# A change to a kernel

A Trainium2 kernel in raw Bass. Each change is traced through the code before it is run; then its result is given, and at the end why.

## The inputs

From the reference program:

~~~python
kernel_name = 'mk_hybrid_d2_jaxref_r8_b9fbe5'
~~~

The reference program's inputs, by name, type and shape:

~~~text
L0_attn_a_x: float32 [16, 256, 128]
L0_attn_a_ln_w: float32 [128]
L0_attn_a_ln_b: float32 [128]
L0_attn_a_w_qkv: float32 [128, 192]
L0_attn_a_w_out: float32 [64, 128]
L0_attn_b_Wg: float32 [128, 128]
L0_attn_b_Wc: float32 [128, 128]
L0_attn_b_w1: float32 [128, 128]
L0_attn_b_w2: float32 [128, 128]
L0_attn_b_w3: float32 [128, 128]
L0_attn_b_ln_w: float32 [128]
L0_attn_b_ffn_w: float32 [128]
L0_ffn_router_w: float32 [160, 128]
L0_ffn_expert_bias: float32 [160]
L0_ffn_w_gate: float32 [160, 64, 128]
L0_ffn_w_down: float32 [160, 128, 64]
L0_ffn_w_gate_shared: float32 [64, 128]
L0_ffn_w_down_shared: float32 [128, 64]
L1_attn_a_W_in: float32 [128, 512]
L1_attn_a_b_in: float32 [512]
L1_attn_a_conv_w: float32 [256, 1, 4]
L1_attn_a_conv_b: float32 [256]
L1_attn_a_A: float32 [256, 16]
L1_attn_a_C: float32 [256, 16]
L1_attn_a_Dp: float32 [256]
L1_attn_a_W_out: float32 [256, 128]
L1_attn_a_b_out: float32 [128]
L1_attn_b_wq: float32 [128, 128]
L1_attn_b_wk: float32 [128, 128]
L1_attn_b_wv: float32 [128, 128]
L1_attn_b_wo: float32 [128, 128]
L1_ffn_W_r: float32 [128, 128]
L1_ffn_W_k: float32 [128, 128]
L1_ffn_W_v: float32 [128, 128]
L1_ffn_mu_r: float32 [128]
L1_ffn_mu_k: float32 [128]
~~~

## The kernel

This version passes the check below. Parts that the changes do not touch are left out, as marked.

~~~python
from contextlib import ExitStack
import concourse.bass as bass
from concourse import mybir
F32 = mybir.dt.float32
BF16 = mybir.dt.bfloat16
I32 = mybir.dt.int32
ACT = mybir.ActivationFunctionType
ALU = mybir.AluOpType
AX = mybir.AxisListType
P = 128
D = 128
SEQ = 256
# ... lines 13 to 22 left out
HROWS = 64
NEG = -1.0e30
START = 2
class Signal:
    def __init__(self, nc, ctx, name, per=1, steps=STEPS, start=START):
        self.sem = ctx.enter_context(nc.semaphore(name))
        self.per, self.steps, self.start = per, steps, start
    def at(self, run, i, c=None):
        return i * self.per + (self.start + run * self.steps * self.per + (self.per if c is None else c))
# ... lines 32 to 36 left out
def program(nc, a):
    ctx = ExitStack()
    with ctx:
# ... lines 40 to 42 left out
        def signal(name, per=1, steps=STEPS, start=START):
            s = Signal(nc, ctx, name, per, steps, start)
            signals.append(s)
            return s
        def semaphore(name):
            return ctx.enter_context(nc.semaphore(name))
        psum = ctx.enter_context(nc.psum_tensor("psum", [P, 8, 512], F32))
        X = sb("X", [P, TILES, D])
        ident = sb("ident", [P, P])
# ... lines 52 to 66 left out
        def view(shape, dt=F32, at=None):
            n = 1
            for k in shape[1:]:
                n *= k
            words = n if dt in (F32, I32) else (n + 1) // 2
            o = used[0] if at is None else at
            used[0] = o + words
            assert used[0] <= ARENA, used[0]
            v = arena[0:shape[0], o:o + words]
            if dt != F32:
                v = v.bitcast(dt)
            if len(shape) > 2:
                names = [f"d{k}" for k in range(len(shape) - 1)]
                v = v.rearrange("p (" + " ".join(names) + ") -> p " + " ".join(names),
                                **{m: k for m, k in zip(names[1:], shape[2:])})
            return v
# ... lines 83 to 103 left out
        for t, n in ((ident, "ident"), (identb, "identb"), (mask_kq, "mask_kq"), (mask_qk, "mask_qk")):
# ... lines 105 to 116 left out
        def stand(eng):
            eng.sem_inc(stood, 1)
        def inverse_deviations(pool, i, r, second=None):
            pool.wait_ge(f_mv.sem, f_mv.at(r, i))
            stand(pool)
            scale, offset = (1.0, EPS) if second is None else (1.0 + second, EPS * second)
            pool.tensor_scalar(rstd[:], mv[:, :, 1], scale, offset, ALU.mult, ALU.add).then_inc(f_rstd.sem, 1)
            pool.wait_ge(f_rstd.sem, f_rstd.at(r, i, 1))
            stand(pool)
# ... lines 126 to 159 left out
        a_qt = signal("a_qt", 2, start=START + 2)
        a_kt = signal("a_kt", 2, start=START + 2)
        a_sc = signal("a_sc", 4, start=START + 4)
        a_exp = signal("a_exp", 4)
        a_av = signal("a_av", 4, start=START + 4)
# ... lines 165 to 168 left out
        def cos_vector(dve, layer):
# ... lines 170 to 172 left out
            def squares(s):
                dve.wait_ge(a_qkv.sem, a_qkv.at(0, s))
                dve.tensor_tensor(SQ, QKV[:, :, 0:128], QKV[:, :, 0:128], ALU.mult).then_inc(a_sq.sem, 1)
                dve.wait_ge(a_sq.sem, a_sq.at(0, s))
                dve.tensor_reduce(SS, SQ.rearrange("p t (h d) -> p t h d", d=DH), AX.X, ALU.add).then_inc(a_ss.sem, 1)
            def normal(s):
# ... lines 179 to 182 left out
                for k in range(2):
                    dve.tensor_tensor(
                        QN[:, k], QKV[:, :, 64 * k:64 * k + 64].rearrange("p t (h d) -> p t h d", d=DH),
                        RN[:, :, 8 * k:8 * k + 8].unsqueeze(3).broadcast_to([P, TPI, 8, DH]), ALU.mult).then_inc(link.sem, link.one())
# ... lines 187 to 197 left out
            def divide(i):
# ... lines 199 to 202 left out
                dve.tensor_tensor(OT, psum[:, 3, 0:256], REC, ALU.mult).then_inc(a_ot.sem, 1)
            def add(i):
                dve.wait_ge(a_y.sem, a_y.at(0, i))
                xs = X[:, bass.ds(i * TPI, TPI), :].rearrange("p t d -> p (t d)")
                dve.tensor_tensor(xs, psum[:, 0, :], xs, ALU.add).then_inc(a_x.sem, 1)
            def step(i, u, first=False, left=STEPS):
                if left >= 1:
                    normal(i + 1)
                if not first:
# ... lines 212 to 226 left out
            step(0, 0, first=True)
            step(1, 1)
            with dve.Fori(1, STEPS // 2 - 2) as i2:
# ... lines 230 to 246 left out
        def cos_scalar(act, layer):
# ... lines 248 to 297 left out
            with act.Fori(0, STEPS // 2 - 2) as i2:
# ... lines 299 to 302 left out
        def cos_gpsimd(pool, layer):
# ... lines 304 to 309 left out
            def values(s, u):
                pool.wait_ge(a_qkv.sem, a_qkv.at(0, s))
                pool.wait_ge(a_av.sem, a_av.before(0, s - 1))
                stand(pool)
# ... lines 314 to 321 left out
            with pool.Fori(0, STEPS // 2 - 2) as i2:
# ... lines 323 to 336 left out
        def head_scores(pe, bank, kt, qt, k):
            pe.matmul(psum[:, bank, 0:256], kt[0:k, 0:128], qt[0:k, :], start=True, stop=False, skip_group_check=True)
            pe.matmul(psum[:, bank, 256:384], kt[0:k, 128:256], qt[0:k, 128:256], start=False, stop=False, skip_group_check=True)
        def mask_scores(pe, bank):
            v = psum[:, bank, :].rearrange("p (a q) -> p a q", q=256)[:, :, 0:128]
            return pe.matmul(v, identb[:], mask_kq[:].unsqueeze(1).broadcast_to([P, 2, P]), start=False, stop=True, skip_group_check=True)
        def weigh_values(pe, n, vp, pr, between=None):
            for half in range(2):
                for kt in range(2):
                    if between is not None and half + kt:
                        between()
                    for r in range(4):
                        lo, hi = (0, 256) if kt == 0 else (128, 256)
                        mm = pe.matmul(psum[32 * r:32 * r + 32, 3, 256 * half + lo:256 * half + hi],
# ... lines 351 to 353 left out
                                       skip_group_check=True, tile_position=(0, 32 * r))
            return mm
        def cos_tensor(pe, layer):
            pe.wait_ge(constants, 17)
            def project(s):
# ... lines 359 to 361 left out
                for j in range(TPI):
                    mm = pe.matmul(psum[:, 1 + j // 2, 192 * (j % 2):192 * (j % 2) + 192], XT[:, P * j:P * j + P],
                                   w_qkv[:], start=True, stop=True, skip_group_check=True)
# ... lines 365 to 379 left out
            def scores(i, u, n):
# ... lines 381 to 384 left out
                for r in range(4):
                    b, h = r // 2, n + 4 * (r % 2)
                    c, lo = h // 2, HROWS * (h % 2)
                    head_scores(pe, 4 + r, KT[lo:lo + HROWS, u, b, c], QT[lo:lo + HROWS, u, b, c], SPLIT)
# ... lines 389 to 397 left out
            def output(i):
                pe.wait_ge(a_ot.sem, a_ot.at(0, i))
                for b in range(2):
                    for t in range(2):
                        mm = pe.matmul(psum[:, 0, P * (2 * b + t):P * (2 * b + t) + P], OT[:, P * t:P * t + P],
                                       w_out[:, b, :], start=True, stop=True, skip_group_check=True)
                mm.then_inc(a_y.sem, 1)
            def step(i, u, first=False, left=STEPS):
                scores(i, u, 0)
                scores(i, u, 1)
                if not first:
# ... lines 409 to 432 left out
            step(0, 0, first=True)
            step(1, 1)
            with pe.Fori(1, STEPS // 2 - 2) as i2:
# ... lines 436 to 452 left out
        def front_stats(dve, i, r):
            link = Order(f_link, r, i)
            for j in range(TPI):
                dve.bn_stats(stats[:, j, :], X[:, bass.ds(i * TPI + j, 1), :].rearrange("p a d -> p (a d)")).then_inc(link.sem, link.one())
            dve.wait_ge(link.sem, link.so_far())
            stand(dve)
# ... lines 459 to 464 left out
        def front_scale(dve, i, r, saved=None, saved_run=0):
# ... lines 466 to 469 left out
            for j in range(TPI):
                dve.tensor_scalar(XN[:, j, :], X[:, bass.ds(i * TPI + j, 1), :].rearrange("p a d -> p (a d)"),
                                  mv[:, j, 0:1], rstd[:, j:j + 1], ALU.subtract, ALU.mult).then_inc(f_xn.sem, 1)
# ... lines 473 to 475 left out
        def front_tensor(pe, i, r):
            pe.wait_ge(f_xn.sem, f_xn.at(r, i))
            pe.wait_ge(f_xt.sem, f_xt.before(r, i))
            for j in range(TPI):
                mm = pe.transpose(psum[:, 0, P * j:P * j + P], XN[:, j, :], ident[:])
# ... lines 481 to 509 left out
        def glru_vector(dve, layer):
# ... lines 511 to 517 left out
            def step(i, left=STEPS):
# ... lines 519 to 523 left out
                dve.tensor_tensor(BETA, psum[:, 2, :], BETA, ALU.mult).then_inc(link.sem, link.one())
                dve.wait_ge(link.sem, link.so_far())
                dve.wait_ge(g_y.sem, g_y.before(0, i))
                stand(dve)
                for b in range(2):
                    s = slice(SEQ * b, SEQ * b + SEQ)
                    dve.tensor_tensor_scan(HX[:, s], KEEP[:, s], BETA[:, s], 0.0, ALU.mult, ALU.add).then_inc(g_hx.sem, 1)
# ... lines 531 to 534 left out
                dve.scalar_tensor_tensor(HN, HX, ffn_w[:, 0:1], RMS, ALU.mult, ALU.mult).then_inc(g_hn.sem, 1)
                sums(1)
                dve.wait_ge(g_sig.sem, g_sig.at(0, i))
                dve.tensor_tensor(GATE, psum[:, 4, :], GATE, ALU.mult).then_inc(link.sem, link.one())
                dve.wait_ge(link.sem, link.so_far())
                dve.tensor_tensor(GATE, psum[:, 5, :], GATE, ALU.mult).then_inc(g_gate.sem, 1)
# ... lines 541 to 544 left out
                xs = X[:, bass.ds(i * TPI, TPI), :].rearrange("p t d -> p (t d)")
# ... lines 546 to 550 left out
            with dve.Fori(0, STEPS - 2) as i:
# ... lines 552 to 554 left out
        def glru_scalar(act, layer):
            r = front_run(layer)
            with act.Fori(0, STEPS) as i:
# ... lines 558 to 563 left out
                act.activation(BETA, psum[:, 1, :], ACT.Sigmoid).then_inc(g_beta.sem, 1)
                act.activation(KEEP, psum[:, 1, :], ACT.Sigmoid, scale=-1.0).then_inc(g_beta.sem, 1)
# ... lines 566 to 572 left out
                act.activation(GATE, psum[:, 4, :], ACT.Sigmoid).then_inc(g_sig.sem, 1)
# ... lines 574 to 576 left out
        def glru_tensor(pe, layer):
            r = front_run(layer)
            with pe.Fori(0, STEPS) as i:
# ... lines 580 to 590 left out
                for j in range(TPI):
                    s = slice(P * j, P * j + P)
                    pe.matmul(psum[:, 6, s], HX[:, s], ident[:], start=True, stop=False, skip_group_check=True)
                    mm = pe.matmul(psum[:, 6, s], GATE[:, s], w2_t[:], start=False, stop=True, skip_group_check=True)
# ... lines 595 to 613 left out
        def ffn_vector(dve, layer):
            r, run = front_run(layer), earlier(layer)
            dve.memset(XS[:, :, 0:1], 0.0).then_inc(h_zero, 1)
            dve.tensor_scalar(one_minus_mu[:], mu[:], -1.0, 1.0, ALU.mult, ALU.add).then_inc(h_zero, 1)
            def step(i, left=STEPS):
                last = left == 0
                link = Order(h_link, run, i)
                for m in range(2):
                    dve.wait_ge(h_prev.sem, h_prev.at(run, i, m + 1))
                    dve.scalar_tensor_tensor(MIX[:, m], XS[:, :, 1:SEQ + 1], mu[:, m:m + 1], MIX[:, m],
                                             ALU.mult, ALU.add).then_inc(h_mix.sem, 1)
# ... lines 625 to 631 left out
                dve.tensor_tensor(KK, KK, KK, ALU.mult).then_inc(h_k.sem, 1)
                dve.wait_ge(h_v.sem, h_v.at(run, i))
                dve.wait_ge(h_r.sem, h_r.at(run, i))
                dve.tensor_tensor(R_, psum[:, 3, :], R_, ALU.mult).then_inc(h_mul.sem, 1)
                dve.wait_ge(h_mul.sem, h_mul.at(run, i))
                xs = X[:, bass.ds(i * TPI, TPI), :].rearrange("p t d -> p (t d)")
# ... lines 638 to 641 left out
            with dve.Fori(0, STEPS - 2) as i:
# ... lines 643 to 647 left out
        def ffn_scalar(act, layer):
# ... lines 649 to 658 left out
            def step(i, last):
# ... lines 660 to 662 left out
                act.activation(R_, psum[:, 1, :], ACT.Sigmoid).then_inc(h_r.sem, 1)
# ... lines 664 to 669 left out
            with act.Fori(0, STEPS - 1) as i:
                step(i, False)
            step(STEPS - 1, True)
        def ffn_gpsimd(pool, layer):
            r, run = front_run(layer), earlier(layer)
            with pool.Fori(0, STEPS) as i:
                inverse_deviations(pool, i, r)
        def ffn_tensor(pe, layer):
# ... lines 678 to 694 left out
            with pe.Fori(0, STEPS - 1) as i:
# ... lines 696 to 733 left out
        def mamba_vector(dve, layer):
# ... lines 735 to 749 left out
            def convolve(i):
# ... lines 751 to 753 left out
                for k in range(TAPS):
                    if k:
                        dve.wait_ge(m_conv.sem, m_conv.at(0, i, 2 * k))
                    for e in range(E2):
                        if k == 0:
                            ins = dve.tensor_scalar(XCS[:, e], XP[:, e, :, 0:SEQ], conv_w[:, e, 0:1], conv_b[:, e:e + 1], ALU.mult, ALU.add)
                        else:
                            ins = dve.scalar_tensor_tensor(XCS[:, e], XP[:, e, :, k:k + SEQ], conv_w[:, e, k:k + 1], XCS[:, e], ALU.mult, ALU.add)
# ... lines 762 to 764 left out
            with dve.Fori(0, STEPS - 2) as i:
# ... lines 766 to 768 left out
            with dve.Fori(0, STEPS) as i:
# ... lines 770 to 772 left out
                for e in range(E2):
                    dve.scalar_tensor_tensor(ym(e), XC[:, e, bass.ds(i * W, W)], m_d[:, e:e + 1], psum[:, 1 + e, :], ALU.mult, ALU.add).then_inc(m_ym.sem, 1)
                for e in range(E2):
                    dve.wait_ge(m_ym.sem, m_ym.at(0, i, e + 1))
                    dve.tensor_tensor(ym(e), ym(e), Z[:, e, bass.ds(i * W, W)], ALU.mult).then_inc(m_ym.sem, 1)
                xt = X[:, bass.ds(i * TPI, TPI), :]
# ... lines 779 to 781 left out
                xs = X[:, bass.ds(i * TPI, TPI), :].rearrange("p t d -> p (t d)")
                dve.tensor_tensor(xs, psum[:, 3, :], xs, ALU.add).then_inc(m_x.sem, 1)
        m_xc = signal("m_xc")
        def mamba_scalar(act, layer):
            r = front_run(layer)
            act.wait_ge(m_zero, 1)
            def step(i):
# ... lines 789 to 797 left out
                for e in range(E2):
                    act.activation(Z[:, e, bass.ds(i * W, W)], psum[:, 1 + E2 + e, :], ACT.Sigmoid, bias=b_in[:, E2 + e:E2 + e + 1]).then_inc(m_xp.sem, 1)
                act.wait_ge(m_conv.sem, m_conv.at(0, i))
                act.activation(XC[:, :, bass.ds(i * W, W)], XCS.rearrange("p e b q -> p e (b q)"), ACT.Copy).then_inc(m_xc.sem, 1)
                act.wait_ge(m_u_ps.sem, m_u_ps.at(0, i))
                act.activation(U16[:, bass.ds(i * 2, 2), :], psum[0:STATE, 5, :].rearrange("p (b q) -> p b q", b=2), ACT.Copy).then_inc(m_u.sem, 1)
            def recur(g, first, last):
                for t in range(first, last):
# ... lines 806 to 811 left out
            with act.Fori(0, STEPS // 2) as i:
# ... lines 813 to 821 left out
        def mamba_sync(sp, layer):
            def spread(g):
                sp.wait_ge(m_u.sem, m_u.at(0, (g + 1) * STEPS // 2 - 1))
                if g:
                    sp.wait_ge(m_spread, 16 * HALF)
                for s in range(HALF):
                    sp.dma_start(U[STATE * s:STATE * s + STATE, g, :], U16[:, HALF * g + s, :]).then_inc(m_spread, 16)
            def collect(g):
                sp.wait_ge(m_h[g], SEQ)
                for s in range(HALF):
                    sp.dma_start(H16[:, HALF * g + s, :], H[STATE * s:STATE * s + STATE, g, :]).then_inc(m_gather, 16)
# ... lines 833 to 835 left out
            sp.wait_ge(m_gather, 16 * HALF)
            collect(1)
        def mamba_tensor(pe, layer):
            r = front_run(layer)
            with pe.Fori(0, STEPS) as i:
# ... lines 841 to 851 left out
            def output(i):
                pe.wait_ge(m_ym.sem, m_ym.before(0, i))
                for e in range(E2):
                    mm = pe.matmul(psum[:, 1 + e, :], m_ct[:, e, :], H16[:, bass.ds(i * 2, 2), :].rearrange("p b q -> p (b q)"), start=True, stop=True)
# ... lines 856 to 858 left out
                for j in range(TPI):
                    s = slice(P * j, P * j + P)
                    for e in range(E2):
                        mm = pe.matmul(psum[:, 3, s], YM[:, e, s], m_wo[:, e, :], start=(e == 0), stop=(e == E2 - 1), skip_group_check=True)
                mm.then_inc(m_out.sem, 1)
            for g in range(2):
                pe.wait_ge(m_gather, 16 * HALF * (g + 1))
                with pe.Fori(g * STEPS // 2, (g + 1) * STEPS // 2) as i:
# ... lines 867 to 899 left out
        r_qt = signal("r_qt", 8, start=START + 8)
        r_kt = signal("r_kt", 4, start=START + 4)
# ... lines 902 to 904 left out
        r_sc = signal("r_sc", 8, start=START + 8)
        r_exp = signal("r_exp", 8, start=START + 8)
        r_av = signal("r_av", 8, start=START + 8)
# ... lines 908 to 912 left out
        def rope_vector(dve, layer):
# ... lines 914 to 916 left out
            def turn(s):
                link = Order(r_link, 0, s)
                dve.wait_ge(r_qkv.sem, r_qkv.at(0, s))
                for k in range(2):
# ... lines 921 to 923 left out
                    dve.tensor_tensor(RT[:, k].rearrange("p t h (u d) -> p t (h u) d", u=2), x, c, ALU.mult).then_inc(link.sem, link.one())
                    for h in range(2):
                        sn = sin[:, h].unsqueeze(2).broadcast_to([P, TPI, NH, DH // 2])
                        dve.tensor_tensor(RU[:, k, :, :, 4 * h:4 * h + 4], xh[:, :, :, 1 - h, :], sn, ALU.mult).then_inc(link.sem, link.one())
# ... lines 928 to 954 left out
            def divide(i, b):
# ... lines 956 to 960 left out
                dve.tensor_tensor(OT2[:, b], psum[:, 3, 0:256], REC2, ALU.mult).then_inc(r_ot.sem, 1)
# ... lines 962 to 966 left out
            def add(i):
                dve.wait_ge(r_y.sem, r_y.at(0, i))
                xs = X[:, bass.ds(i * TPI, TPI), :].rearrange("p t d -> p (t d)")
                dve.tensor_tensor(xs, psum[:, 0, :], xs, ALU.add).then_inc(r_x.sem, 1)
            def step(i, u, first=False, left=STEPS):
                if left >= 1:
                    largest(i + 1, range(0, 8))
                if not first:
# ... lines 975 to 996 left out
            step(0, 0, first=True)
            step(1, 1)
            with dve.Fori(1, STEPS // 2 - 2) as i2:
# ... lines 1000 to 1005 left out
        def rope_scalar(act, layer):
# ... lines 1007 to 1076 left out
            with act.Fori(0, STEPS // 2 - 2) as i2:
# ... lines 1078 to 1081 left out
        def rope_gpsimd(pool, layer):
# ... lines 1083 to 1091 left out
            def values(s, u):
                pool.wait_ge(r_qkv.sem, r_qkv.at(0, s))
                pool.wait_ge(r_av.sem, r_av.before(0, s - 1))
                stand(pool)
# ... lines 1096 to 1103 left out
            with pool.Fori(0, STEPS // 2 - 2) as i2:
# ... lines 1105 to 1110 left out
        def rope_tensor(pe, layer):
            r = front_run(layer)
            pe.wait_ge(r_zero, 4)
            def project(s, j):
# ... lines 1115 to 1122 left out
                pe.matmul(psum[:, max(0, j - 1), 0:384], XT[:, P * j:P * j + P], w_qkvt[:], start=True, stop=True, skip_group_check=True).then_inc(r_qkv_ps.sem, 1)
# ... lines 1124 to 1146 left out
            def largest(s, u, heads):
                for m in heads:
# ... lines 1149 to 1154 left out
                    pe.matmul(psum[:, bank, 0:128], q[0:SPLIT, 0:128], kk[0:SPLIT, 0:128], start=True, stop=False, skip_group_check=True)
                    pe.matmul(psum[:, bank, 128:384], q[0:SPLIT, 128:256], kk[0:SPLIT, :], start=False, stop=False, skip_group_check=True)
                    v = psum[:, bank, 0:384].rearrange("p (a q) -> p a q", q=P)[:, 0:3:2, :]
                    pe.matmul(v, identb[:], mask_qk[:].unsqueeze(1).broadcast_to([P, 2, P]), start=False, stop=True, skip_group_check=True).then_inc(r_s1.sem, 1)
# ... lines 1159 to 1179 left out
            def output(i):
                pe.wait_ge(r_ot.sem, r_ot.at(0, i))
                for j in range(TPI):
                    mm = pe.matmul(psum[:, 0, P * j:P * j + P], OT2[:, j // 2, P * (j % 2):P * (j % 2) + P], w_ot[:],
                                   start=True, stop=True, skip_group_check=True)
                mm.then_inc(r_y.sem, 1)
            def step(i, u, first=False, left=STEPS):
# ... lines 1187 to 1193 left out
                for g in range(8):
# ... lines 1195 to 1197 left out
                    if g == 0 and not first:
# ... lines 1199 to 1234 left out
            step(0, 0, first=True)
            step(1, 1)
            with pe.Fori(1, STEPS // 2 - 2) as i2:
# ... lines 1238 to 1244 left out
        INTER = 64
        ROUTED_SCALE = 2.5
        SLOT_TILES = -(-(TOK * TOPK // P + NE) // 8) * 8
        GROUP = 4
        GROUPS = SLOT_TILES // GROUP
        UNROLL = 4
        GSTEPS = GROUPS // UNROLL
        assert GROUPS % UNROLL == 0 and GROUPS <= P
        EW = INTER + D
        router_t = weight("router_t", [D, NE])
        e_bias = weight("e_bias", [P, NE])
        sh_gate = weight("sh_gate", [D, INTER])
        sh_down = weight("sh_down", [INTER, D])
        earlier_tokens = weight("earlier_tokens", [P, P], BF16)
        other_tokens = weight("other_tokens", [P, P], BF16)
        slot_tile = weight("slot_tile", [P, GROUP])
# ... lines 1261 to 1272 left out
        EXPERT_COL = sb("EXPERT_COL", [P, GROUP])
        EXPERT = sb("EXPERT", [1, GROUP, P], I32)
        used[0] = 0
        MASK = view([P, TILES, NE], BF16)
        COMB = view([P, TILES, NE])
        step_part = used[0]
        PROB = view([P, TPI, NE])
        REST = view([P, TPI, NE])
        SG = view([P, TPI * INTER])
        HE = view([P, TPI * INTER])
        HT = view([INTER, W])
        used[0] = step_part
        XNS = view([P, TPI, D])
        SLOTM = view([P, TPI, NE])
        JUNK = view([P, TOPK, NE], BF16)
        used[0] = step_part
        COUNT = view([P, NE], I32)
        NTILES = view([P, NE])
        INCL = view([P, NE])
        FIRST = view([P, NE])
        JUNK2 = view([P, GROUP, NE], BF16)
        used[0] = max(used[0], step_part + 2 * TPI * NE + 2 * TPI * INTER + W)
# ... lines 1295 to 1303 stand in the diff
        GATHERED = view([P, TPI, TOPK, D])
        cleared = semaphore("cleared")
        e_saved = signal("e_saved", 16)
        e_lg = signal("e_lg")
        e_logit = signal("e_logit", 2)
        e_prob = signal("e_prob")
        e_link = signal("e_link", 2 * TPI + 5)
        e_comb = signal("e_comb")
        e_mask = signal("e_mask")
        e_x = signal("e_x")
        e_h = signal("e_h")
        e_sg = signal("e_sg")
        e_he = signal("e_he")
        e_tr = signal("e_tr")
        e_ht = signal("e_ht")
        e_y = signal("e_y")
        e_cnt = signal("e_cnt")
        o_link = signal("o_link", 9, 1)
        o_row = signal("o_row", 1, 1)
        o_expert = signal("o_expert", 1, 1)
        s_xn = [signal(f"s_xn{j}", 16) for j in range(TPI)]
        s_a = signal("s_a", TPI)
        s_slotm = signal("s_slotm", TPI)
        s_s8 = signal("s_s8", TPI)
        s_idx = signal("s_idx", TPI)
        s_w = signal("s_w", TPI * TOPK)
# ... lines 1330 to 1344 stand in the diff
        g_w = signal("g_w", TPI)
        g_sum = signal("g_sum", TPI * TOPK, start=START + TPI * TOPK)
        def moe_vector(dve, layer):
            r, run = front_run(layer), earlier(layer)
            def route(i, last):
                if not last:
                    front_stats(dve, i + 1, r)
                dve.wait_ge(e_lg.sem, e_lg.at(run, i))
                dve.wait_ge(e_comb.sem, e_comb.before(run, i))
                for k in range(2):
                    dve.tensor_tensor(PROB[:, 2 * k:2 * k + 2, :], psum[:, 6 + k, 0:2 * NE].rearrange("p (t c) -> p t c", t=2),
                                      e_bias[:].unsqueeze(1).broadcast_to([P, 2, NE]), ALU.add).then_inc(e_logit.sem, 1)
                if not last:
                    front_scale(dve, i + 1, r, e_saved, run)
                dve.wait_ge(e_sg.sem, e_sg.at(run, i))
                dve.wait_ge(e_tr.sem, e_tr.before(run, i))
                dve.tensor_tensor(HE, psum[:, 1, 0:TPI * INTER], SG, ALU.mult).then_inc(e_he.sem, 1)
                link = Order(e_link, run, i)
                dve.wait_ge(e_prob.sem, e_prob.at(run, i))
                stand(dve)
# ... lines 1365 to 1367 left out
                stand(dve)
# ... lines 1369 to 1373 left out
                dve.tensor_scalar(MASK[:, bass.ds(i * TPI, TPI), :], REST, 0.0, None, ALU.is_lt).then_inc(e_mask.sem, 1)
# ... lines 1375 to 1377 left out
                dve.scalar_tensor_tensor(REST, REST, 0.0, PROB, ALU.is_lt, ALU.mult).then_inc(link.sem, link.one())
                dve.wait_ge(link.sem, link.so_far())
                dve.tensor_scalar(SUM[:], SUM[:], ROUTED_SCALE, None, ALU.mult).then_inc(link.sem, link.one())
                dve.wait_ge(link.sem, link.so_far())
                dve.tensor_tensor(COMB[:, bass.ds(i * TPI, TPI), :], REST, SUM[:].unsqueeze(2).broadcast_to([P, TPI, NE]), ALU.mult).then_inc(e_comb.sem, 1)
                dve.wait_ge(e_y.sem, e_y.at(run, i))
                xs = X[:, bass.ds(i * TPI, TPI), :].rearrange("p t d -> p (t d)")
# ... lines 1385 to 1388 left out
            with dve.Fori(0, STEPS - 1) as i:
# ... lines 1390 to 1402 left out
            dve.tensor_tensor_scan(INCL, ones_row[:], NTILES, 0.0, ALU.mult, ALU.add).then_inc(link.sem, link.one())
            dve.wait_ge(link.sem, link.so_far())
            dve.tensor_tensor(FIRST, INCL, NTILES, ALU.subtract).then_inc(link.sem, link.one())
            for q in range(GROUP):
                ins = dve.scalar_tensor_tensor(JUNK2[:, q], INCL, slot_tile[:, q:q + 1], ones_row[:], ALU.is_le, ALU.mult, accum_out=EXPERT_COL[:, q:q + 1])
# ... lines 1408 to 1410 left out
            dve.tensor_scalar(FIRST, FIRST, float(P), None, ALU.mult).then_inc(link.sem, link.one())
            dve.tensor_scalar(EXPERT_COL[:], EXPERT_COL[:], NE - 1.0, None, ALU.min).then_inc(link.sem, link.one())
            dve.wait_ge(o_row.sem, o_row.at(run, 0))
            dve.tensor_copy(EXPERT[:], psum[0:1, 4, :].rearrange("p (q g) -> p q g", q=GROUP)).then_inc(o_expert.sem, 1)
            link.close()
            def place(i, first):
                for j in range(TPI):
                    t = bass.ds(i * TPI + j, 1)
                    dve.wait_ge(s_a.sem, s_a.at(run, i, j + 1))
                    dve.scalar_tensor_tensor(SLOTM[:, j], psum[:, 2, 0:NE], 1.0, MASK[:, t, :].rearrange("p a e -> p (a e)"),
                                             ALU.add, ALU.mult).then_inc(s_slotm.sem, 1)
                    dve.wait_ge(s_slotm.sem, s_slotm.at(run, i, j + 1))
                    stand(dve)
                    dve.max(S8[:, j], SLOTM[:, j]).then_inc(s_s8.sem, 1)
                    dve.wait_ge(s_s8.sem, s_s8.at(run, i, j + 1))
                    if not first:
                        dve.wait_ge(s_rows[j].sem, s_rows[j].before(2 * run, i))
                    dve.tensor_scalar(SLOTS_NOW[:, j], S8[:, j], -1.0, None, ALU.add).then_inc(s_idx.sem, 1)
                    dve.tensor_scalar(SLOTS[:, t, :].rearrange("p a k -> p (a k)"), S8[:, j], -1.0, None, ALU.add)
                    dve.wait_ge(s_w.sem, s_w.at(run, i, TOPK * j))
                    for k in range(TOPK):
                        dve.scalar_tensor_tensor(JUNK[:, k], SLOTM[:, j], S8[:, j, k:k + 1], COMB[:, t, :].rearrange("p a e -> p (a e)"),
                                                 ALU.is_equal, ALU.mult, accum_out=W8[:, j, k:k + 1]).then_inc(s_w.sem, 1)
                    dve.wait_ge(s_w.sem, s_w.at(run, i, TOPK * j + TOPK))
                    dve.tensor_copy(WEIGHTS[:, t, :].rearrange("p a k -> p (a k)"), W8[:, j]).then_inc(s_wk.sem, 1)
# ... lines 1436 to 1464 stand in the diff
        def sum_rows(dve, i, run, last, tiles):
            for j in tiles:
                x = X[:, bass.ds(i * TPI + j, 1), :].rearrange("p a d -> p (a d)")
                if j == 0:
                    for t in range(TPI):
                        dve.tensor_copy(W8[:, t], WEIGHTS[:, bass.ds(i * TPI + t, 1), :].rearrange("p a k -> p (a k)")).then_inc(g_w.sem, 1)
                    dve.wait_ge(g_w.sem, g_w.at(run, i))
                dve.wait_ge(s_rows[j].sem, s_rows[j].at(2 * run + 1, i))
                if not last:
                    dve.tensor_copy(SLOTS_NOW[:, j], SLOTS[:, bass.ds((i + 1) * TPI + j, 1), :].rearrange("p a k -> p (a k)")).then_inc(g_idx.sem, 1)
                for k in range(TOPK):
                    if k:
                        dve.wait_ge(g_sum.sem, g_sum.at(run, i, TOPK * j + k))
                    dve.scalar_tensor_tensor(x, GATHERED[:, j, k], W8[:, j, k:k + 1], x, ALU.mult, ALU.add).then_inc(g_sum.sem, 1)
        def summed(dve, i, run):
            dve.wait_ge(g_sum.sem, g_sum.at(run, i))
            stand(dve)
        def gather(pool, run):
            with pool.Fori(0, STEPS) as i:
                for j in range(TPI):
                    pool.wait_ge(g_idx.sem, g_idx.at(run, i, j + 1))
                    pool.wait_ge(g_sum.sem, g_sum.at(run, i, TOPK * (j + 1 - TPI)))
                    stand(pool)
                    for k in range(TOPK):
                        pool.indirect_dma_start(out=GATHERED[:, j, k], out_offset=None, in_=slot_results,
                                                in_offset=bass.IndirectOffsetOnAxis(ap=SLOTS_NOW[:, j, k:k + 1], axis=0)).then_inc(s_rows[j].sem, 16)
        def moe_scalar(act, layer):
            r, run = front_run(layer), earlier(layer)
            def tokens(i):
                act.wait_ge(f_xt_ps.sem, f_xt_ps.at(r, i))
                act.wait_ge(e_h.sem, e_h.before(run, i))
                act.activation(XT[:], psum[:, 0, :], ACT.Copy).then_inc(f_xt.sem, 1)
            def route(i, last):
                act.wait_ge(e_h.sem, e_h.at(run, i))
                act.wait_ge(e_he.sem, e_he.before(run, i))
                act.activation(SG, psum[:, 1, 0:TPI * INTER], ACT.Sigmoid).then_inc(e_sg.sem, 1)
                act.wait_ge(e_logit.sem, e_logit.at(run, i))
                act.activation(PROB, PROB, ACT.Sigmoid).then_inc(e_prob.sem, 1)
                if not last:
                    tokens(i + 1)
                act.wait_ge(e_tr.sem, e_tr.at(run, i))
                act.wait_ge(e_y.sem, e_y.before(run, i))
                act.activation(HT, psum[0:INTER, 3, :], ACT.Copy).then_inc(e_ht.sem, 1)
            tokens(0)
            with act.Fori(0, STEPS - 1) as i:
                route(i, False)
            route(STEPS - 1, True)
            def transposed(g, p):
# ... lines 1513 to 1538 stand in the diff
                group(0, p, first=(p == 0))
            with act.Fori(1, GSTEPS - 1) as g:
                for p in range(UNROLL):
                    group(g, p)
            for p in range(UNROLL):
                group(GSTEPS - 1, p, left=UNROLL - 1 - p)
            store(GSTEPS - 1, UNROLL)
        def moe_gpsimd(pool, layer):
            r, run = front_run(layer), earlier(layer)
            with pool.Fori(0, STEPS) as i:
                inverse_deviations(pool, i, r)
            pool.wait_ge(cleared, 16)
            with pool.Fori(0, STEPS) as i:
                for j in range(TPI):
                    pool.wait_ge(s_idx.sem, s_idx.at(run, i, j + 1))
                    pool.wait_ge(s_xn[j].sem, s_xn[j].at(run, i))
                    stand(pool)
                    for k in range(TOPK):
                        pool.indirect_dma_start(out=slot_rows, out_offset=bass.IndirectOffsetOnAxis(ap=SLOTS_NOW[:, j, k:k + 1], axis=0),
                                                in_=XNS[:, j], in_offset=None).then_inc(s_rows[j].sem, 16)
            for j in range(TPI):
                pool.wait_ge(s_rows[j].sem, s_rows[j].end(2 * run))
            def load(g, p):
                pool.dma_start(XSB[:, p], rows_of_group(slot_rows, g * UNROLL + p)).then_inc(c_ld[p].sem, 16)
            for p in range(UNROLL):
                load(0, p)
            pool.wait_ge(o_expert.sem, o_expert.at(run, 0))
            for p in range(3):
                expert_weights(pool, 0, p, (3,))
            with pool.Fori(0, GSTEPS - 1) as g:
                for p in range(UNROLL):
                    pool.wait_ge(c_tr.sem, c_tr.at(run, g, p + 1))
                    stand(pool)
                    load(g + 1, p)
                    weights_ahead(pool, run, g, p, 3)
            for p in range(UNROLL - 3):
                weights_ahead(pool, run, GSTEPS - 1, p, 3)
            for p in range(UNROLL):
                pool.wait_ge(c_st[p].sem, c_st[p].end(run))
        def rows_of_group(dram, g):
            return dram[bass.ds(g * (GROUP * P), GROUP * P), :].rearrange("(q s) d -> s q d", q=GROUP)
# ... lines 1580 to 1586 stand in the diff
            expert_weights(eng, g + (p + 3) // UNROLL, (p + 3) % UNROLL, (q,))
        def moe_sync(sp, layer):
            r, run = front_run(layer), earlier(layer)
            with sp.Fori(0, STEPS) as i:
                sp.wait_ge(f_xn.sem, f_xn.at(r, i))
                sp.dma_start(normalised[bass.ds(i * W, W), :].rearrange("(t p) d -> p t d", p=P), XN[:]).then_inc(e_saved.sem, 16)
            sp.wait_ge(e_saved.sem, e_saved.end(run))
            sp.wait_ge(o_row.sem, o_row.at(run, 0))
            for j in range(TPI):
                sp.dma_start(XNS[:, j], normalised[P * j:P * j + P, :]).then_inc(s_xn[j].sem, 16)
            with sp.Fori(1, STEPS) as i:
                for j in range(TPI):
                    sp.wait_ge(s_rows[j].sem, s_rows[j].before(2 * run, i))
# ... lines 1600 to 1611 stand in the diff
            pe.matmul(psum[:, 2, 0:NE], ones[0:1, :], zeros[0:1, 0:NE], start=True, stop=True, skip_group_check=True)
            def count(i):
                pe.wait_ge(e_mask.sem, e_mask.at(run, i))
                for j in range(TPI):
                    mm = pe.matmul(psum[:, 2, 0:NE], onesb[:], MASK[:, bass.ds(i * TPI + j, 1), :].rearrange("p a e -> p (a e)"),
                                   start=False, stop=True, skip_group_check=True)
                mm.then_inc(e_cnt.sem, 1)
            def route(i, first, last):
                pe.wait_ge(f_xt.sem, f_xt.at(r, i))
                pe.wait_ge(e_logit.sem, e_logit.before(run, i))
                for j in range(TPI):
                    o = psum[:, 6 + j // 2, NE * (j % 2):NE * (j % 2) + NE]
                    mm = pe.matmul(o, XT[:, P * j:P * j + P], router_t[:], start=True, stop=True, skip_group_check=True)
                mm.then_inc(e_lg.sem, 1)
                pe.wait_ge(e_he.sem, e_he.before(run, i))
                for j in range(TPI):
                    mm = pe.matmul(psum[:, 1, INTER * j:INTER * j + INTER], XT[:, P * j:P * j + P], sh_gate[:], start=True, stop=True, skip_group_check=True)
                mm.then_inc(e_h.sem, 1)
                if not first:
# ... lines 1631 to 1635 left out
                stand(pe)
                for j in range(TPI):
                    mm = pe.transpose(psum[0:INTER, 3, P * j:P * j + P], HE[:, INTER * j:INTER * j + INTER], ident[:])
# ... lines 1639 to 1641 left out
                for j in range(TPI):
                    mm = pe.matmul(psum[:, 5, P * j:P * j + P], HT[:, P * j:P * j + P], sh_down[:], start=True, stop=True, skip_group_check=True)
# ... lines 1644 to 1646 left out
            with pe.Fori(1, STEPS - 1) as i:
                route(i, False, False)
            route(STEPS - 1, False, True)
            count(STEPS - 1)
            pe.wait_ge(o_link.sem, o_link.at(run, 0))
            pe.matmul(psum[:, 2, 0:NE], ident[:], FIRST, start=True, stop=True, skip_group_check=True)
            pe.wait_ge(constants, 14)
            for q in range(GROUP):
                mm = pe.matmul(psum[0:1, 4, P * q:P * q + P], EXPERT_COL[:, q:q + 1], ident[:], start=True, stop=True, skip_group_check=True)
            mm.then_inc(o_row.sem, 1)
            with pe.Fori(0, STEPS) as i:
                for j in range(TPI):
                    m = MASK[:, bass.ds(i * TPI + j, 1), :].rearrange("p a e -> p (a e)")
                    pe.matmul(psum[:, 2, 0:NE], earlier_tokens[:], m, start=False, stop=True, skip_group_check=True).then_inc(s_a.sem, 1)
                    pe.wait_ge(s_slotm.sem, s_slotm.at(run, i, j + 1))
                    pe.matmul(psum[:, 2, 0:NE], other_tokens[:], m, start=False, stop=True, skip_group_check=True)
            def transposes(g, p):
                pe.wait_ge(c_ld[p].sem, c_ld[p].at(run, g))
                pe.wait_ge(c_xt.sem, c_xt.at(run, g, p - 1))
                for q in range(GROUP):
# ... lines 1667 to 1693 stand in the diff
            hidden(0, 0)
# ... lines 1695 to 1707 stand in the diff
        ENGINES = 4
        def begin(eng):
            eng.wait_ge(primed, 1)
            eng.wait_ge(loaded, 16 * (FIRST_WEIGHTS + 1))
        def barriers(layers):
            return sum(k != "moe" for k in LAYERS[:layers])
        def finish(eng, layer):
            eng.drain().then_inc(phase_done, 1)
            if layer == 0:
                eng.wait_ge(loaded_all, 16 * (len(weights) - FIRST_WEIGHTS))
            eng.wait_ge(phase_done, ENGINES * barriers(layer + 1))
        block = ctx.enter_context(nc.Block())
        @block.sync
        def _(sp):
            for s in signals:
                if s.start:
                    sp.sem_inc(s.sem, s.start)
            sp.sem_inc(primed, 1)
            for t, src in weights[:FIRST_WEIGHTS]:
                sp.dma_start(t[:], src).then_inc(loaded, 16)
            for t, src in weights[FIRST_WEIGHTS:]:
                sp.dma_start(t[:], src).then_inc(loaded_all, 16)
            sp.wait_ge(constants, 14)
            sp.dma_start(slot_rows.rearrange("(p r) d -> p (r d)", p=P).rearrange("p (n z) -> p n z", z=512),
                         zeros[:].unsqueeze(1).broadcast_to([P, SLOT_TILES * D // 512, 512])).then_inc(cleared, 16)
            moe_sync(sp, 1)
            moe_sync(sp, 3)
            mamba_sync(sp, 4)
            sp.wait_ge(phase_done, ENGINES * barriers(len(LAYERS)))
            sp.dma_start(a["out"].rearrange("(t p) d -> p t d", p=P), X[:]).then_inc(stored, 16)
            sp.wait_ge(stored, 16)
# ... lines 1739 to 1820 left out
def layout(inputs):
    import numpy as np
    contiguous = np.ascontiguousarray
    def of(layer):
        return lambda name: np.asarray(inputs[layer + "_" + name])
    out = {}
    w = of("L0_attn_a")
    out["x"] = w("x").reshape(TOK, D)
    out["w_qkv"] = w("w_qkv")
    out["ln_w"], out["ln_b"] = w("ln_w").reshape(D, 1), w("ln_b").reshape(D, 1)
    inner = w("w_out").shape[0]
    w_out = np.zeros((P, 2, D), np.float32)
    w_out[:inner, 0] = w_out[inner:, 1] = w("w_out")
    out["w_out"] = w_out
    w = of("L0_attn_b")
    for name, source in (("wg_t", "Wg"), ("wc_t", "Wc"), ("w1_t", "w1"), ("w2_t", "w2"), ("w3_t", "w3")):
        out[name] = contiguous(w(source).T)
    out["rms_w"], out["ffn_w"] = w("ln_w").reshape(D, 1), w("ffn_w").reshape(D, 1)
    w = of("L0_ffn")
    experts, width = w("w_gate").shape[:2]
    out["router_t"] = contiguous(w("router_w").T)
    out["e_bias"] = contiguous(np.broadcast_to(w("expert_bias").reshape(1, experts), (P, experts)))
# ... lines 1843 to 1849 stand in the diff
    out["other_tokens"] = (~earlier).astype(mybir.dt.np(BF16))
    out["slot_tile"] = np.arange(P * 4, dtype=np.float32).reshape(P, 4)
    w = of("L1_attn_a")
    out["w_in"] = w("W_in").reshape(D, 4, P)
    out["b_in"] = contiguous(w("b_in").reshape(4, P).T)
    out["conv_w"] = contiguous(w("conv_w").reshape(2, P, -1).transpose(1, 0, 2))
    out["conv_b"] = contiguous(w("conv_b").reshape(2, P).T)
    out["m_a"] = contiguous(w("A").reshape(2, P, -1).transpose(1, 0, 2))
    out["m_ct"] = contiguous(w("C").T.reshape(-1, 2, P))
    out["m_d"] = contiguous(w("Dp").reshape(2, P).T)
    out["m_wo"] = contiguous(w("W_out").reshape(2, P, D).transpose(1, 0, 2))
    out["m_bo"] = contiguous(np.broadcast_to(w("b_out").reshape(1, D), (P, D)))
    w = of("L1_ffn")
    for name, source in (("wr_t", "W_r"), ("wk_t", "W_k"), ("wv_t", "W_v")):
        out[name] = contiguous(w(source).T)
    out["mu"] = np.stack([w("mu_r"), w("mu_k")], 1)
    w = of("L1_attn_b")
    order = np.concatenate([np.arange(0, DH, 2), np.arange(1, DH, 2)])
    rows = (np.arange(D // DH)[:, None] * DH + order[None]).reshape(-1)
# ... lines 1869 to 1875 left out
    out["ident"] = np.eye(P, dtype=np.float32)
# ... lines 1877 to 1881 left out
def kernel(**inputs):
# ... lines 1883 to 1893 left out
    return np.asarray(r.results[0]["out"]).reshape(NSEQ, SEQ, D)
~~~

## The check

Each version is built for the chip and then run in the instruction-level simulator with its race detector on. The run must end, and the outputs must be finite and agree with the reference within bounds. A version can fail by a data race, a semaphore race, a deadlock, NaN or inf, wrong values, a read of memory that it has not written, or a refusal by the build. The simulator fills memory that was never written with NaN and refuses most reads of bytes that still belong to an earlier tile.

## Change 1, to the kernel above

~~~diff
--- before.py
+++ after.py
@@ -1295,9 +1295,7 @@
         XSB = view([P, UNROLL, GROUP, D])
         EWB = view([P, UNROLL, GROUP, EW])
         XSBT = view([P, UNROLL, GROUP * P])
-        SGB = view([P, 2, GROUP * INTER])
-        HEB = view([P, 2, GROUP * INTER])
-        HTB = view([INTER, 2, GROUP * P])
+        HEB = view([P, 2, GROUP // 2 * P])
         YSB = view([P, UNROLL, GROUP, D])
         assert used[0] <= GATHER_AT
         used[0] = GATHER_AT
@@ -1330,15 +1328,12 @@
         s_wk = signal("s_wk", TPI)
         s_rows = [signal(f"s_rows{j}", 16 * TOPK, start=0) for j in range(TPI)]
         c_ld = [signal(f"c_ld{p}", 16, GSTEPS, start=0) for p in range(UNROLL)]
-        c_ew = [[signal(f"c_ew{h}{p}", (32, 16, 16)[h], GSTEPS, start=(START, START, 0)[h]) for p in range(UNROLL)] for h in range(3)]
+        c_ew = [[signal(f"c_ew{h}{p}", (48, 16)[h], GSTEPS, start=(START, 0)[h]) for p in range(UNROLL)] for h in range(2)]
         c_st = [signal(f"c_st{p}", 16, GSTEPS) for p in range(UNROLL)]
         c_tr = signal("c_tr", UNROLL, GSTEPS)
         c_xt = signal("c_xt", UNROLL, GSTEPS)
         c_h = signal("c_h", UNROLL, GSTEPS)
-        c_sg = signal("c_sg", UNROLL, GSTEPS)
         c_he = signal("c_he", UNROLL, GSTEPS)
-        c_htr = signal("c_htr", UNROLL, GSTEPS)
-        c_ht = signal("c_ht", UNROLL, GSTEPS)
         c_y = signal("c_y", UNROLL, GSTEPS)
         c_ysb = signal("c_ysb", UNROLL, GSTEPS)
         g_idx = signal("g_idx", TPI)
@@ -1436,29 +1431,15 @@
             place(0, True)
             with dve.Fori(1, STEPS) as i:
                 place(i, False)
-            def silu(g, p):
-                dve.wait_ge(c_sg.sem, c_sg.at(run, g, p + 1))
-                dve.wait_ge(c_htr.sem, c_htr.at(run, g, p - 1))
-                dve.tensor_tensor(HEB[:, p % 2], psum[:, 2, 256 * (p % 2):256 * (p % 2) + 256], SGB[:, p % 2], ALU.mult).then_inc(c_he.sem, 1)
-            def evacuate(g, p):
-                dve.wait_ge(c_htr.sem, c_htr.at(run, g, p + 1))
-                dve.wait_ge(c_y.sem, c_y.at(run, g, p - 1))
-                dve.tensor_copy(HTB[:, p % 2], psum[0:INTER, 3 + p % 2, :]).then_inc(c_ht.sem, 1)
             def results(g, p):
                 dve.wait_ge(c_y.sem, c_y.at(run, g, p + 1))
                 dve.wait_ge(c_st[p].sem, c_st[p].before(run, g))
-                dve.tensor_copy(YSB[:, p], psum[:, 5 + p % 2, :].rearrange("p (q d) -> p q d", q=GROUP)).then_inc(c_ysb.sem, 1)
-            silu(0, 0)
-            with dve.Fori(0, GSTEPS - 1) as g:
+                first = 3 + 2 * (p % 2)
+                dve.tensor_copy(YSB[:, p].rearrange("p (c h) d -> p h c d", h=2),
+                                psum[:, first:first + 2, 0:256].rearrange("p h (c d) -> p h c d", c=2)).then_inc(c_ysb.sem, 1)
+            with dve.Fori(0, GSTEPS) as g:
                 for p in range(UNROLL):
-                    evacuate(g, p)
-                    silu(g + (p + 1) // UNROLL, (p + 1) % UNROLL)
                     results(g, p)
-            for p in range(UNROLL):
-                evacuate(GSTEPS - 1, p)
-                if p < UNROLL - 1:
-                    silu(GSTEPS - 1, p + 1)
-                results(GSTEPS - 1, p)
             dve.wait_ge(s_wk.sem, s_wk.end(run))
             for j in range(TPI):
                 dve.tensor_copy(SLOTS_NOW[:, j], SLOTS[:, j]).then_inc(g_idx.sem, 1)
@@ -1513,26 +1494,21 @@
                 act.wait_ge(c_tr.sem, c_tr.at(run, g, p + 1))
                 act.wait_ge(c_h.sem, c_h.at(run, g, p - 1))
                 act.activation(XSBT[:, p], psum[:, p % 2, :], ACT.Copy).then_inc(c_xt.sem, 1)
-            def sigmoid(g, p):
+            def gated(g, p):
                 act.wait_ge(c_h.sem, c_h.at(run, g, p + 1))
-                act.wait_ge(c_he.sem, c_he.at(run, g, p - 1))
-                act.activation(SGB[:, p % 2], psum[:, 2, 256 * (p % 2):256 * (p % 2) + 256], ACT.Sigmoid).then_inc(c_sg.sem, 1)
+                act.wait_ge(c_y.sem, c_y.at(run, g, p - 1))
+                act.activation(HEB[:, p % 2], psum[:, 2 + 5 * (p % 2), 0:256], ACT.Silu).then_inc(c_he.sem, 1)
             def store(g, p):
                 act.wait_ge(c_ysb.sem, c_ysb.at(run, g, p))
                 act.dma_start(rows_of_group(slot_results, g * UNROLL + p - 1), YSB[:, (p - 1) % UNROLL]).then_inc(c_st[(p - 1) % UNROLL].sem, 16)
-            act.wait_ge(o_expert.sem, o_expert.at(run, 0))
-            for p in range(3):
-                expert_weights(act, 0, p, (2,))
             transposed(0, 0)
             transposed(0, 1)
-            sigmoid(0, 0)
+            gated(0, 0)
             def group(g, p, first=False, left=UNROLL):
                 if left >= 2:
                     transposed(g + (p + 2) // UNROLL, (p + 2) % UNROLL)
-                if left >= 3:
-                    weights_ahead(act, run, g, p, 2)
                 if left >= 1:
-                    sigmoid(g + (p + 1) // UNROLL, (p + 1) % UNROLL)
+                    gated(g + (p + 1) // UNROLL, (p + 1) % UNROLL)
                 if not first:
                     store(g, p)
             for p in range(UNROLL):
@@ -1580,7 +1556,7 @@
         def expert_weights(eng, g, p, tiles):
             for q in tiles:
                 e = eng.value_load(EXPERT[0:1, q, bass.ds(g * UNROLL + p, 1)], min_val=0, max_val=NE - 1)
-                eng.dma_start(EWB[:, p, q], a["expert_w"][bass.ds(e * P, P), :]).then_inc(c_ew[max(q - 1, 0)][p].sem, 16)
+                eng.dma_start(EWB[:, p, q], a["expert_w"][bass.ds(e * P, P), :]).then_inc(c_ew[q // 3][p].sem, 16)
         def weights_ahead(eng, run, g, p, q):
             eng.wait_ge(c_y.sem, c_y.at(run, g, p))
             stand(eng)
@@ -1600,12 +1576,12 @@
                     sp.dma_start(XNS[:, j], normalised[bass.ds(i * W + j * P, P), :]).then_inc(s_xn[j].sem, 16)
             sp.wait_ge(o_expert.sem, o_expert.at(run, 0))
             for p in range(UNROLL):
-                expert_weights(sp, 0, p, (0, 1))
+                expert_weights(sp, 0, p, (0, 1, 2))
             with sp.Fori(0, GSTEPS - 1) as g:
                 for p in range(UNROLL):
                     sp.wait_ge(c_y.sem, c_y.at(run, g, p + 1))
                     stand(sp)
-                    expert_weights(sp, g + 1, p, (0, 1))
+                    expert_weights(sp, g + 1, p, (0, 1, 2))
         def moe_tensor(pe, layer):
             r, run = front_run(layer), earlier(layer)
             pe.wait_ge(constants, 14)
@@ -1667,27 +1643,22 @@
                     mm = pe.transpose(psum[:, p % 2, P * q:P * q + P], XSB[:, p, q], ident[:])
                 mm.then_inc(c_tr.sem, 1)
             def hidden(g, p):
-                for h in range(3):
+                for h in range(2):
                     pe.wait_ge(c_ew[h][p].sem, c_ew[h][p].at(run, g))
                 pe.wait_ge(c_xt.sem, c_xt.at(run, g, p + 1))
                 pe.wait_ge(c_he.sem, c_he.at(run, g, p - 1))
                 for q in range(GROUP):
-                    o = 256 * (p % 2) + INTER * q
-                    mm = pe.matmul(psum[:, 2, o:o + INTER], XSBT[:, p, P * q:P * q + P], EWB[:, p, q, 0:INTER], start=True, stop=True, skip_group_check=True)
+                    o, lo = P * (q // 2), INTER * (q % 2)
+                    mm = pe.matmul(psum[lo:lo + INTER, 2 + 5 * (p % 2), o:o + P], EWB[:, p, q, 0:INTER], XSBT[:, p, P * q:P * q + P],
+                                   start=True, stop=True, skip_group_check=True, tile_position=(0, lo))
                 mm.then_inc(c_h.sem, 1)
-            def hidden_transposes(g, p):
+            def results(g, p):
                 pe.wait_ge(c_he.sem, c_he.at(run, g, p + 1))
-                pe.wait_ge(c_ht.sem, c_ht.at(run, g, p - 1))
-                stand(pe)
-                for q in range(GROUP):
-                    mm = pe.transpose(psum[0:INTER, 3 + p % 2, P * q:P * q + P], HEB[:, p % 2, INTER * q:INTER * q + INTER], ident[:])
-                mm.then_inc(c_htr.sem, 1)
-            def results(g, p):
-                pe.wait_ge(c_ht.sem, c_ht.at(run, g, p + 1))
                 pe.wait_ge(c_ysb.sem, c_ysb.at(run, g, p - 1))
                 for q in range(GROUP):
-                    mm = pe.matmul(psum[:, 5 + p % 2, P * q:P * q + P], HTB[:, p % 2, P * q:P * q + P],
-                                   EWB[0:INTER, p, q, INTER:EW], start=True, stop=True, skip_group_check=True)
+                    c, lo = P * (q // 2), INTER * (q % 2)
+                    mm = pe.matmul(psum[:, 3 + 2 * (p % 2) + q % 2, c:c + P], HEB[lo:lo + INTER, p % 2, c:c + P],
+                                   EWB[lo:lo + INTER, p, q, INTER:EW], start=True, stop=True, skip_group_check=True, tile_position=(lo, 0))
                 mm.then_inc(c_y.sem, 1)
             transposes(0, 0)
             transposes(0, 1)
@@ -1695,13 +1666,11 @@
             with pe.Fori(0, GSTEPS - 1) as g:
                 for p in range(UNROLL):
                     transposes(g + (p + 2) // UNROLL, (p + 2) % UNROLL)
-                    hidden_transposes(g, p)
                     hidden(g + (p + 1) // UNROLL, (p + 1) % UNROLL)
                     results(g, p)
             for p in range(UNROLL):
                 if p < UNROLL - 2:
                     transposes(GSTEPS - 1, p + 2)
-                hidden_transposes(GSTEPS - 1, p)
                 if p < UNROLL - 1:
                     hidden(GSTEPS - 1, p + 1)
                 results(GSTEPS - 1, p)
@@ -1843,7 +1812,7 @@
     out["sh_gate"], out["sh_down"] = contiguous(w("w_gate_shared").T), contiguous(w("w_down_shared").T)
     expert_w = np.zeros((experts, D, width + D), np.float32)
     expert_w[:, :, :width] = w("w_gate").transpose(0, 2, 1)
-    expert_w[:, :width, width:] = w("w_down").transpose(0, 2, 1)
+    expert_w[:, :width, width:] = expert_w[:, width:, width:] = w("w_down").transpose(0, 2, 1)
     out["expert_w"] = expert_w.reshape(experts * D, width + D)
     earlier = (np.arange(P)[:, None] < np.arange(P)[None, :])
     out["earlier_tokens"] = earlier.astype(mybir.dt.np(BF16))
~~~

### Trace

1. The hunks, in order.
 - Views: `SGB` and `HTB` go. `HEB` becomes `[P, 2, 256]`. `YSB` moves down the arena.
 - Signals: `c_ew` has two groups, per 48 and 16, with starts START and 0. `c_sg`, `c_htr` and `c_ht` go.
 - Vector: `silu` and `evacuate` go. `results` copies two banks, 3-4 or 5-6, into `YSB[:, p]`.
 - Scalar: `sigmoid` becomes `gated`, a Silu from bank 2 or 7 into `HEB`. The `o_expert` wait and the q=2 weight loads go.
 - `expert_weights`: the semaphore index becomes `q // 3`.
 - Sync: loads q = 0, 1, 2.
 - Tensor: `hidden` writes a transposed hidden tile. `hidden_transposes` goes. `results` uses row tiles at 0 and 64. The loops lose the transpose call.
 - Host layout: w_down is written twice into `expert_w`.

2. Space. The old three views took 512 + 512 + 1024 = 2048 words. The new `HEB` takes 512, so the arena shrinks by 1536 words and `assert used[0] <= GATHER_AT` still holds. `XSB` starts after `used[0] = max(used[0], step_part + ...)`, so `HEB` and `YSB` stay clear of the routing views.

3. Mathematics of `hidden`. The stationary operand `EWB[:, p, q, 0:INTER]` is [d, 64] and the moving operand `XSBT[:, p, P*q:P*q+P]` is [d, 128 tokens]. The product `lhsT.T @ rhs` is [64, 128 tokens], the transposed hidden tile.
 - q=0: partitions 0-63, columns 0-127. q=1: partitions 64-127, columns 0-127.
 - q=2: partitions 0-63, columns 128-255. q=3: partitions 64-127, columns 128-255.
 All of [128, 0:256] is written before Silu reads it. Each matmul is a complete group, so bits cleared by a later `start=True` spoil no sum. Two column tiles share a bank on disjoint partitions, which the Trainium skill allows in its PSUM page. The position `(0, lo)` equals the start partition of the output.

4. Mathematics of `results`. `HEB[lo:lo+64, p%2, c:c+128]` is [64 inter, 128 tokens] for tile q = 2*(c/128) + lo/64. Its moving operand `EWB[lo:lo+INTER, p, q, INTER:EW]` is [64, 128]. For q = 1 and 3 this reads rows 64-127. Were they zero? The layout line now writes `expert_w[:, width:, width:]` too. With width 64 and D 128 that is 64 rows, matching the [64, 128] source. Both operands start on the same partition, and `(lo, 0)` matches.

5. Can the two row tiles collide in a bank? The PSUM page says different row tiles must not write one bank at the same time. The bank is `3 + 2 * (p % 2) + q % 2`: row tile 0 writes only 3 and 5, row tile 64 only 4 and 6. Neighbouring `hidden` calls write 2 and 7, and `transposes` writes 0 and 1. No bank is shared between row tiles.

6. The evacuation. The source is [p, h, c, d], with h the bank and c the 128-column block; that is q = 2c + h. The target `"p (c h) d -> p h c d"` names index 2c + h as well. Shapes are [128, 2, 2, 128] on both sides. Vector reads PSUM and writes SBUF; the advanced-details page says one instruction may read several banks. `YSB` order therefore equals q.

7. Silu. The old value was psum times sigmoid of psum, so Silu is the same function, and the ScalarE page lists it. One ACTIVATE reads PSUM and writes fp32 to SBUF. Empty slots hold zero rows from the `cleared` DMA or, in the second MoE layer, finite rows left by the first, so no NaN arises. Whether the simulator's table covers Silu is not shown by any printed use; other layers use Sigmoid with a multiply.

8. Counts of `c_ew`. q = 0, 1, 2 give index 0 and q = 3 gives 1. Sync adds 3 * 16 = 48 per (g, p). With run 0, g=0 the wait is 2 + 48 = 50, met only by all three full loads. At g=1 it is 98. Next loads for p follow `c_y.at(run, g, p + 1)`, after `hidden` and `results` used that slot, so no later increment can fill an earlier wait. Total is GSTEPS * 48: one initial round and GSTEPS - 1 loop rounds. Group 1 is Pool's, per 16, from start 0, as its wait expects.

9. Reuse distances, with indices n = 4g + p.
 - Hidden bank: `hidden` n waits for n-1 increments of `c_he`, so Silu n-2, the last reader of that bank, is finished.
 - `HEB`: `gated` n waits for n-1 of `c_y`, so results n-2 have read it.
 - Result banks: `results` n waits for n-1 of `c_ysb`, so copy n-2 is finished.
 - `XSBT[:, p]`: last read by `hidden` n-4; `transposed` waits for `hidden` n-2.
 - `YSB[:, p]`: `c_st[p].before` is kept.
 At n=0 the waits ask for start - 1 = 1, below the primed 2. At g=1, p=0 the `hidden` wait is 2 + 4 - 1 = 5, meaning Silu 0 to 2; n-2 = 2.

10. Deadlock by hand. Tensor: T0, T1, H0, then T2, H1, R0, T3, H2, R1. Scalar: X0, X1, G0, X2, G1, X3, G2, store 0.
 - T2 needs X0; X2 needs T2 and H0; H1 needs X1; G1 needs H1.
 - R0 needs G0; G2 needs H2 and R0. H2 needs X2 and G0.
 - R1 needs G1. Store 0 needs copy 0, from R0.
 Middle trip: H(n+1) needs X(n+1) and G(n-1); G(n+1) needs R(n-1), issued before H(n+1). No cycle. The tail has `left` 3, 2, 1, 0, which makes X only for p=0, 1 and G only for p=0 to 2, matching `if p < UNROLL - 2` and `if p < UNROLL - 1`.

11. Weights and loads. Sync's round g+1 for p needs R(4g+p), and `hidden` uses it only at 4g+p+4. Pool's `weights_ahead` for index n+3 needs R(n-1), reached before H(n+3). `load(g + 1, p)` still follows `c_tr`. Sync reaches `expert_weights` after the row copies, as before, and its `o_expert` wait stands before it reads `EXPERT`.

12. Removed waits. Scalar no longer reads `EXPERT`, so its `o_expert` wait has nothing left to guard. Bank 4, which Vector reads into `EXPERT`, is first rewritten by `results(0, 0)`. Tensor gets there after `c_ew`, whose loads follow `o_expert`. Bank 7 was last read for router logits at `e_logit`; `count(STEPS - 1)` waits `e_mask`, which lies downstream of it through `e_prob`. Bank 2's last Vector read is covered by the final `s_slotm` wait.
 The dropped `stand(pe)` only increments `stood` after the waits of the removed block; `results` keeps its own waits before its first matmul.

13. Leaving the layer. The last Silu is awaited by `results`. The last copies and stores pass `c_st[p].end(run)` on Pool before any gather, and the gathers feed the sums that the next front needs. A question remains over `YSB`'s lower address: could the next layer's opening memset on Vector meet a store still reading? The `mamba_vector` opening and the place of its buffers are left out, so that is not settled.

14. Sync now issues 24 `value_load` calls per layer against 16. The Trainium skill does not give a register limit, and nothing printed shows one reached.

15. Weighing. No printed line produces a fault. The riskiest new access is the upper row tile in `results`, closed by `3 + 2 * (p % 2) + q % 2` for the banks and by the doubled w_down for the data. Residual doubts are Silu support, registers and the moved `YSB`. The forecast is that the version passes.

Verdict before the run: it passes the check (chance of passing: 82 in 100).

### Result

The version passed the check.

## Why change 1 passed

A near version failed with a data race:

~~~text
PsumBankConflict: PSUM bank conflict (core 0): Activation READ(psum) and the earlier PE WRITE(psum) both use PSUM bank 2, partitions 0-31, and nothing orders them: the earlier instruction is PE instruction #1529 and engine Activation is only synchronized with PE instructions through #1522.
Prior Instruction I-11314 :  PE Matmult out=[dt.float32@psum_set+1408:[[4096, 64], [1, 128]]] in=[dt.float32@arena_set+15872:[[40704, 128], [1, 128]], dt.float32@arena_set+13184:[[40704, 128], [1, 64]]] start_tensor_calc=True stop_tensor_calc=True tile_size=(128, 64) tile_position=(0, 0) 
[cut]
~~~

From that version to this one:

~~~diff
--- before.py
+++ after.py
@@ -1498,5 +1498,5 @@
                 act.wait_ge(c_h.sem, c_h.at(run, g, p + 1))
                 act.wait_ge(c_y.sem, c_y.at(run, g, p - 1))
-                act.activation(HEB[:, p % 2], psum[:, 2, 256 * (p % 2):256 * (p % 2) + 256], ACT.Silu).then_inc(c_he.sem, 1)
+                act.activation(HEB[:, p % 2], psum[:, 2 + 5 * (p % 2), 0:256], ACT.Silu).then_inc(c_he.sem, 1)
             def store(g, p):
                 act.wait_ge(c_ysb.sem, c_ysb.at(run, g, p))
@@ -1649,6 +1649,6 @@
                 pe.wait_ge(c_he.sem, c_he.at(run, g, p - 1))
                 for q in range(GROUP):
-                    o, lo = 256 * (p % 2) + P * (q // 2), INTER * (q % 2)
-                    mm = pe.matmul(psum[lo:lo + INTER, 2, o:o + P], EWB[:, p, q, 0:INTER], XSBT[:, p, P * q:P * q + P],
+                    o, lo = P * (q // 2), INTER * (q % 2)
+                    mm = pe.matmul(psum[lo:lo + INTER, 2 + 5 * (p % 2), o:o + P], EWB[:, p, q, 0:INTER], XSBT[:, p, P * q:P * q + P],
                                    start=True, stop=True, skip_group_check=True, tile_position=(0, lo))
                 mm.then_inc(c_h.sem, 1)
~~~

The easiest place to break is the PSUM bank that `hidden` fills and `gated` drains. In the earlier kernel both halves lay in bank 2, and `hidden_transposes(g, p)`, issued before the next `hidden`, made Tensor wait on `c_he.at(run, g, p + 1)`. The change deletes that block. Now the only `c_he` wait in `hidden` n is `c_he.at(run, g, p - 1)`, so Silu n-2 is finished but Silu n-1 may still be reading.

The near version kept bank 2 for every p. Its message names a PE write at 1408 = 2 * 512 + 384: odd p, q = 2. The operand addresses differ by 2688, which fits p = 1. Activation is synchronized through #1522, seven before #1529; that fits the last matmul of `hidden(0, 0)`, then four transposes and three matmuls of the next `hidden`. The reader is likely `gated(0, 0)`; its instruction is cut. Disjoint columns did not help: the rule, stated by the PSUM page and enforced in the message, counts bank and quadrant, not address.

`psum[:, 2 + 5 * (p % 2), 0:256]` puts odd groups in bank 7. Silu n-1 and `hidden` n then use different banks, and the last reader of the same bank, Silu n-2, is waited for.

The trace in hindsight. The forecast was right. Step 9 decided it: "`hidden` n waits for n-1 increments of `c_he`, so Silu n-2, the last reader of that bank, is finished", with step 5 giving banks 2 and 7. Step 12 did not connect the removed `c_he` wait with bank 2, so the reason for the second bank went unstated. 

In the simulator the pass settles the doubts over Silu support (step 7), registers (step 14) and the moved `YSB` (step 13). Step 13 rested on left-out lines. No chip run is shown.

To carry over. When a change deletes a stage whose wait stood between a bank's reader and its next writer, recount the remaining waits by PSUM bank and quadrant: separate columns of one bank do not keep two engines apart.
